# A change to a kernel

A Trainium2 kernel in Tile for eight cores. Each change is traced through the code before it is run; then its result is given, and at the end why.

## The inputs

From the reference program:

~~~python
kernel_name = 'mk_seq_postln_d1_jaxref_r4_91b065'
~~~

The reference program's inputs, by name, type and shape, before any split over the cores:

~~~text
L0_attn_hidden_states: bfloat16 [8, 1024, 256]
L0_attn_Wq: bfloat16 [256, 256]
L0_attn_bq: bfloat16 [256]
L0_attn_Wk: bfloat16 [256, 256]
L0_attn_bk: bfloat16 [256]
L0_attn_Wv: bfloat16 [256, 256]
L0_attn_bv: bfloat16 [256]
L0_attn_Wo: bfloat16 [256, 256]
L0_attn_bo: bfloat16 [256]
L0_ffn_ln1_g: bfloat16 [256]
L0_ffn_ln1_b: bfloat16 [256]
L0_ffn_w1: bfloat16 [1024, 256]
L0_ffn_b1: bfloat16 [1024]
L0_ffn_ln2_g: bfloat16 [1024]
L0_ffn_ln2_b: bfloat16 [1024]
L0_ffn_w2: bfloat16 [256, 1024]
L0_ffn_b2: bfloat16 [256]
~~~

## The kernel

This version passes the check below. Lines that stand in the diff are not repeated here, as marked.

~~~python
from contextlib import ExitStack
import concourse.bass as bass
from concourse import mybir
from concourse.libnrt import (
    PhysicalAddress,
    get_dma_mask_from_physical,
    logical_to_physical_core_id,
)
ACT = mybir.ActivationFunctionType
ALU = mybir.AluOpType
AX = mybir.AxisListType
ENG = mybir.EngineType
BF16 = mybir.dt.bfloat16
F32 = mybir.dt.float32
EPS = 1e-5
CORES = ("core_a", "core_b", "hbm")
def input_shard_spec():
    return {
        "L0_attn_hidden_states": (CORES, None, None),
        "L0_ffn_w1": (CORES, None),
        "L0_ffn_w2": (None, CORES),
        "L0_ffn_ln2_g": (CORES,),
        "L0_ffn_ln2_b": (CORES,),
    }
def kernel(tc, ins, outs):
    nc = tc.nc
    out = outs[0]
    x = ins["L0_attn_hidden_states"]
    PE, DVE, SC, GP = nc.tensor, nc.vector, nc.scalar, nc.gpsimd
    with ExitStack() as ctx:
        cst = ctx.enter_context(tc.tile_pool(name="cst", bufs=1))
        wrk = ctx.enter_context(tc.tile_pool(name="wrk", bufs=3))
        ps_mm = ctx.enter_context(tc.tile_pool(name="psmm", bufs=8, space=bass.MemoryType.PSUM))
        def T(shape, dt, name):
            return cst.tile(shape, dt, name=name)
        def mm():
            return ps_mm.tile([128, 512], F32, name="mmps", tag="mm")
        def tpt():
            return ps_mm.tile([128, 2, 512], BF16, name="tpps", tag="mm")
        po_t = mm
        CHUNKS = [(0, 1), (1, 1), (2, 1), (3, 1), (4, 1), (5, 1), (6, 1), (7, 1)]
        NCH = len(CHUNKS)
        recv = [T([128, 8, n * 256], BF16, "recv%d" % k) for k, (_, n) in enumerate(CHUNKS)]
        sc_all = T([128, 8, 2], F32, "sc_all")
        t1_all = T([128, 8, 2, 128], BF16, "t1_all")
        t2c = T([128, 8, 258], BF16, "t2c")
        DVE.memset(t2c[:, :, 256:257], 1.0 / 1024.0)
        DVE.memset(t2c[:, :, 257:258], -1.0 / 1024.0)
        p4_all = T([128, 8, 4], F32, "p4_all")
        shared = [sc_all[:], t1_all[:], t2c[:], p4_all[:]] + [r[:] for r in recv]
        ctx.enter_context(tc.manual_schedule())
        cc = ctx.enter_context(
            tc.collective(replica_groups=[list(range(8))], shared_outs=shared, sems=4 + NCH))
        sem_sc, sem_t1, sem_t2, sem_p4 = cc.sems[0:4]
        sem_o = cc.sems[4:]
        def peer(arm, r):
            base = arm.logical - arm.logical % 8
            phys = logical_to_physical_core_id(base + r, arm.node_id_4)
            return PhysicalAddress.from_phys(phys, node_id=arm.node_id_4), phys
        def push(arm, dst, src, sem, r):
            pa, phys = peer(arm, r)
            mask = get_dma_mask_from_physical(arm.pa.phys, phys)
            cc.remote_dma(dst, src, remote_sem=sem, pid=pa.pnc, routing_id=pa.rid, dma_engine_mask=mask)
            return bin(mask).count("1")
        def push_all(arm, dst, src, sem):
            near, far = [], []
            cross = 0
            for d in range(8):
                pa, phys = peer(arm, d)
                mask = get_dma_mask_from_physical(arm.pa.phys, phys)
                one = bass.Dst(dst, rid=pa.rid, pnc=pa.pnc, write_sem=sem.sem)
                if mask == 0xFFFF:
                    near.append(one)
                else:
                    far.append(one)
                    cross |= mask
            assert len(near) == 4 and len(far) == 4 and bin(cross).count("1") == 8
            cc.remote_dma_fused([
                bass.RemoteDMATransfer(dma_engine_mask=0xFFFF & ~cross, src=bass.Src(src), dsts=near),
                bass.RemoteDMATransfer(dma_engine_mask=cross, src=bass.Src(src), dsts=far),
            ])
        x_sb = T([128, 8, 256], BF16, "x_sb")
        xv = x[0, :, :].rearrange("(p t) d -> p t d", t=8)
        wn = {nm: T([128, 2, 256], BF16, nm + "_n") for nm in ("Wk", "Wv", "Wq", "Wo")}
# ... lines 85 to 93 stand in the diff
        nc.scalar.dma_start(wsh[:, 256:512].rearrange("p (c h) -> p c h", c=2),
                            ins["L0_ffn_w2"][:, :].rearrange("(c p) h -> p c h", p=128))
        nc.sync.dma_start(x_sb[:, 2:4, :], xv[:, 2:4, :])
        nc.scalar.dma_start(bpad[0:1, 0:256], ins["L0_attn_bk"][:].unsqueeze(0))
        nc.sync.dma_start(x_sb[:, 4:6, :], xv[:, 4:6, :])
        nc.sync.dma_start(x_sb[:, 6:8, :], xv[:, 6:8, :])
        wload(nc.sync, "Wq")
        nc.sync.dma_start(bpad[0:1, 256:512], ins["L0_attn_bq"][:].unsqueeze(0))
        wload(nc.sync, "Wv")
        wload(nc.sync, "Wo")
# ... lines 104 to 111 stand in the diff
        DVE.memset(ones_f[:], 1.0)
        o128 = T([128, 128], BF16, "o128")
        DVE.memset(o128[:], 1.0 / 128.0)
        eps6 = T([128, 1], F32, "eps6")
        DVE.memset(eps6[:], 1e-6)
        eps2 = T([128, 1], F32, "eps2")
        DVE.memset(eps2[:], EPS * EPS)
        inv1024 = T([128, 1], BF16, "inv1024")
        DVE.memset(inv1024[:], 1.0 / 1024.0)
        ident = T([128, 128], BF16, "ident")
        GP.memset(ident[:], 0.0)
        GP.affine_select(out=ident[:], in_=ident[:], compare_op=ALU.not_equal, fill=1.0, base=0,
                         pattern=[[-1, 128]], channel_multiplier=1)
        off = {}
        r0 = 0
        for nm, n in [("L0_attn_bv", 2), ("L0_attn_bo", 2), ("L0_ffn_ln2_g", 1), ("L0_ffn_ln2_b", 1),
                      ("L0_ffn_ln1_g", 2), ("L0_ffn_ln1_b", 2), ("L0_ffn_b1", 8), ("L0_ffn_b2", 2)]:
            nc.sync.dma_start(vrows[r0:r0 + n, :], ins[nm][:].rearrange("(c p) -> c p", p=128))
            off[nm] = r0
            r0 += n
        NV = r0
        hm8 = T([128, 8], BF16, "hm8")
        GP.memset(hm8[:], 1.0)
        GP.affine_select(out=hm8[:], in_=hm8[:], compare_op=ALU.is_ge, fill=0.0, base=0,
                         pattern=[[-16, 8]], channel_multiplier=1)
        GP.affine_select(out=hm8[:], in_=hm8[:], compare_op=ALU.is_ge, fill=0.0, base=15,
                         pattern=[[16, 8]], channel_multiplier=-1)
        dsel = T([128, 1152], BF16, "dsel")
        GP.memset(dsel[:], 0.0)
        wkT = T([128, 2, 256], BF16, "wkT")
        wvT = T([128, 2, 256], BF16, "wvT")
        wqT = T([128, 2, 256], BF16, "wqT")
        woC = T([128, 2, 256], BF16, "woC")
        xT = T([128, 2, 1024], BF16, "xT")
        k_sb = T([128, 8, 256], BF16, "k_sb")
        q_sb = T([128, 2, 1024], BF16, "q_sb")
        def w_transpose(nm, dst, ev):
            tp = tpt()
            for dc in range(2):
                for c in range(2):
                    PE.transpose(tp[:, dc, c * 128:(c + 1) * 128], wn[nm][:, c, dc * 128:(dc + 1) * 128], ident[:])
            ev(dst[:], tp[:, :, 0:256])
        def x_transpose(pr, ev):
            tp = tpt()
            for tt in range(2):
                for dc in range(2):
# ... lines 158 to 164 stand in the diff
            for tt in range(2):
                t = pr * 2 + tt
                sl = slice(t * 128, (t + 1) * 128)
                o = pk[:, tt * 256:(tt + 1) * 256]
# ... lines 169 to 187 stand in the diff
            for tt in range(2):
                t = pr * 2 + tt
                for g in range(2):
                    PE.matmul(ksps[:, g:g + 1], k_sb[:, t, g * 128:(g + 1) * 128], ones[:, 0:1],
                              start=(t == 0 and g == 0), stop=(t == 7), skip_group_check=True)
                for c in range(2):
                    PE.matmul(hps[:, c * 256:(c + 1) * 256], x_sb[:, t, c * 128:(c + 1) * 128], k_sb[:, t, :],
                              start=(t == 0 and c == 0), stop=(t == 7), skip_group_check=True)
        qps = {}
        def q_proj(n, g):
            pq = mm()
            qps[n, g] = pq
            ns = slice(n * 512, (n + 1) * 512)
            gs = slice(g * 128, (g + 1) * 128)
# ... lines 202 to 280 stand in the diff
        bvm = T([128, 2, 128], BF16, "bvm")
        dk = T([128, 2, 128], BF16, "dk")
        r_b = T([128, 2, 256], BF16, "r_b")
# ... lines 284 to 302 stand in the diff
        nthr = T([128, 2], F32, "nthr")
        gd = T([128, 1], F32, "gd")
# ... lines 305 to 316 stand in the diff
            DVE.tensor_scalar(thi[:, sl], w, thr[:, i:i + 1], None, ALU.is_gt)
            DVE.tensor_scalar(tlo[:, sl], w, nthr[:, i:i + 1], None, ALU.is_lt)
            DVE.tensor_tensor(out=tq[:, sl], in0=thi[:, sl], in1=tlo[:, sl], op=ALU.subtract)
        def den(n):
            dn = mm()
            k = 0
            for c in range(4):
                for g in range(2):
                    o = c * 256 + g * 128
                    PE.matmul(dn[:, 0:128], dsel[:, o:o + 128], q_sb[:, g, (n * 4 + c) * 128:(n * 4 + c + 1) * 128],
                              start=(k == 0), stop=(k == 7))
                    k += 1
            return dn
        def den_act(dn):
            ln = wrk.tile([128, 128], F32, name="lnz")
            z = wrk.tile([128, 128], BF16, name="zz")
# ... lines 333 to 397 stand in the diff
                sl = slice((pr * 2 + tt) * 128, (pr * 2 + tt + 1) * 128)
                o = py[pr][:, tt * 256:(tt + 1) * 256]
                PE.matmul(o, o128[:], bocb[:], start=(tt == 0), stop=False, skip_group_check=True)
                for c in range(2):
                    PE.matmul(o, xT[:, c, sl], cmat[:, c, :], start=False, stop=False, skip_group_check=True)
        def y_mm(pr):
            for tt in range(2):
                sl = slice((pr * 2 + tt) * 128, (pr * 2 + tt + 1) * 128)
                o = py[pr][:, tt * 256:(tt + 1) * 256]
                for g in range(2):
                    PE.matmul(o, qn[:, g, sl], m_sb[:, g, :], start=False, stop=(g == 1), skip_group_check=True)
        def yt(t):
            return py[t // 2][:, (t % 2) * 256:(t % 2) * 256 + 256]
        def y_var(t, eng):
            if eng is SC:
                jk = wrk.tile([128, 256], BF16, name="jka")
                SC.activation(jk[:], yt(t), ACT.Square, scale=1.0 / 16.0, accum_out=mv[:, t, 1:2])
# ... lines 415 to 427 stand in the diff
                for i in range(4):
                    PE.transpose(tp[:, 0, i * 128:(i + 1) * 128], hn[:, n * 4 + i, dc * 128:(dc + 1) * 128], ident[:])
                o = hT[:, dc, n * 512:(n + 1) * 512]
                if engs[dc] is SC:
                    SC.activation(o, tp[:, 0, :], ACT.Identity,
                                  scale=col("L0_ffn_ln1_g", dc), bias=col("L0_ffn_ln1_b", dc))
# ... lines 434 to 485 stand in the diff
        g2 = T([128, 8, 1024], BF16, "g2")
        osb = [T([128, n * 256], BF16, "osb%d" % k) for k, (_, n) in enumerate(CHUNKS)]
        nv = T([128, 8], F32, "nv")
        vv = T([128, 8], F32, "vv")
        rs = T([128, 8], F32, "rs")
        sz = T([128, 8], F32, "sz")
        rf = T([128, 8], F32, "rf")
        def ffn1(n, j):
            ns = slice(n * 512, (n + 1) * 512)
            pf = mm()
            for dc in range(2):
                PE.matmul(pf[:], t1_all[:, j, dc, :], hT[:, dc, ns], start=(dc == 0), stop=(dc == 1))
            SC.activation(gT[:, j, ns], pf[:], ACT.Gelu, scale=delta[:, 0:1], bias=col("L0_ffn_b1", j))
        def g_sq(n, j, eng):
            ns = slice(n * 512, (n + 1) * 512)
            if eng is SC:
                SC.activation(g2[:, j, ns], gT[:, j, ns], ACT.Square)
            else:
                eng.tensor_tensor(out=g2[:, j, ns], in0=gT[:, j, ns], in1=gT[:, j, ns], op=ALU.mult)
        po = {}
        def ffn2(t, js):
            if t not in po:
                po[t] = mm()
            p = po[t]
            sl = slice(t * 128, (t + 1) * 128)
            for j in js:
                PE.matmul(p[:, 0:258], gT[:, j, sl], t2c[:, j, 0:258], start=(j == 0), stop=(j == 7), skip_group_check=True)
                PE.matmul(p[:, 258:259], g2[:, j, sl], t2c[:, j, 256:257], start=False, stop=(j == 7), skip_group_check=True)
        zbuf = {}
        def tail_nv(t, p):
            c = slice(t, t + 1)
            DVE.tensor_scalar(nv[:, c], p[:, 256:257], p[:, 257:258], p[:, 258:259], ALU.mult, ALU.add)
            DVE.tensor_scalar(vv[:, c], nv[:, c], EPS, EPS, ALU.add, ALU.max)
            GP.tensor_tensor(out=rs[:, c], in0=vv[:, c], in1=nhalf[:, 0:1], op=ALU.pow)
        def tail_z(t, p):
            c = slice(t, t + 1)
            zbuf[t] = wrk.tile([128, 256], F32, name="zt")
            DVE.scalar_tensor_tensor(out=zbuf[t][:], in0=p[:, 0:256], scalar=rs[:, c], in1=xc[:, t, :],
                                     op0=ALU.mult, op1=ALU.add)
        def tail_sq(t):
            c = slice(t, t + 1)
            jk = wrk.tile([128, 256], F32, name="jk2")
            DVE.tensor_tensor_reduce(out=jk[:], in0=zbuf[t][:], in1=zbuf[t][:], scale=1.0 / 256.0, scalar=EPS,
                                     op0=ALU.mult, op1=ALU.add, accum_out=sz[:, c])
            GP.tensor_tensor(out=rf[:, c], in0=sz[:, c], in1=nhalf[:, 0:1], op=ALU.pow)
        def tail_c(t):
            c = slice(t, t + 1)
            k = [i for i, (a, n) in enumerate(CHUNKS) if a <= t < a + n][0]
            o = (t - CHUNKS[k][0]) * 256
            DVE.tensor_scalar(osb[k][:, o:o + 256], zbuf[t][:], rf[:, c], None, ALU.mult)
        ov = out[:, :, :].rearrange("r (p t) d -> p r t d", t=8)
        def ship(k):
            t0, n = CHUNKS[k]
            ts = slice(t0, t0 + n)
            for arm in tc.SwitchCoreId([ENG.Pool, ENG.SP], n=256):
                r = arm.logical % 8
                if r:
                    push(arm, recv[k][:, r, :], osb[k][:], sem_o[k], 0)
                else:
                    cc.wait_entry_barrier(synchronizes=[recv[k][:]])
                    nc.sync.dma_start(ov[:, 0, ts, :], osb[k][:].rearrange("p (t d) -> p t d", t=n))
                    total = sum(bin(get_dma_mask_from_physical(peer(arm, s)[1], arm.pa.phys)).count("1")
                                for s in range(1, 8))
                    cc.wait_inc(sem_o[k], total, acquire=[recv[k][:]])
                    nc.sync.dma_start(ov[:, 1:8, ts, :], recv[k][:, 1:8, :].rearrange("p r (t d) -> p r t d", t=n))
        def gather_t2():
            DVE.tensor_reduce(out=s4[:], in_=p4_all[:].rearrange("p r f -> p f r"), op=ALU.add, axis=AX.X)
            DVE.scalar_tensor_tensor(out=ccol[:, 0:2], in0=s4[:, 0:2], scalar=delta[:, 1:2],
                                     in1=col("L0_ffn_b2", 0, 2), op0=ALU.mult, op1=ALU.add)
            DVE.tensor_copy(ccol[:, 2:4], s4[:, 2:4])
            pb = mm()
            for qi in range(2):
                for c in range(2):
                    PE.matmul(pb[:, qi * 256:(qi + 1) * 256],
                              ccol[:, qi * 2 + c:qi * 2 + c + 1].to_broadcast([128, 128]), cmat[:, c, :],
                              start=(c == 0), stop=(c == 1))
            DVE.tensor_tensor(out=t2f[:], in0=t2s[:], in1=pb[:, 256:512], op=ALU.subtract)
            DVE.tensor_copy(crow[:], pb[:, 0:256])
            for arm in tc.SwitchCoreId([ENG.Pool], n=256):
# ... lines 565 to 588 stand in the diff
                tail_nv(t, po[t])
            if 0 <= t - 1 < 8:
                tail_z(t - 1, po[t - 1])
                tail_sq(t - 1)
            if 0 <= t - 2 < 8:
                tail_c(t - 2)
                for k, (t0, n) in enumerate(CHUNKS):
# ... lines 596 to 604 stand in the diff
                if jj == 7:
                    tail(t)
        while todo:
            t, jj = todo.pop(0)
            ffn2(t, [jj])
            if jj == 7:
                tail(t)
        for t in range(4, 8):
            ffn2(t, range(8))
            tail(t)
        tail(8)
        tail(9)
~~~

## The check

Each version is built for the chip and then run in the instruction-level simulator with its race detector on. The run must end, and the outputs must be finite and agree with the reference within bounds. A version can fail by a data race, a semaphore race, a deadlock, NaN or inf, wrong values, a read of memory that it has not written, or a refusal by the build. The simulator fills memory that was never written with NaN and refuses most reads of bytes that still belong to an earlier tile. Tile gives a tile its slot at its first write; tiles of one tag take their slots in the order in which the code first writes them, while other ready work may be reordered; a deadlock over slots is found when the kernel is built. The race detector takes semaphore waits and drains, with what follows from them, as order. Queue order serves between TensorE's matmuls and transposes, except in the row-tile case below; on another engine it does not order a compute instruction's write after an earlier compute instruction's read, whatever the distance. It also counts as data races, when nothing orders them, two engines on one PSUM bank and 32-partition quadrant, reads included; two matmuls from different row tiles of one tiling mode into one bank and quadrant; and two Pool instructions in which different Q7 cores both read or both write the same 16 partitions, the cores being counted from each operand's start partition. A wait on an engine's compute instruction covers its earlier compute instructions. Most reads of SBUF or PSUM bytes last written under another tensor's name are refused, padding included.

## Change 1, to the kernel above

~~~diff
--- before.py
+++ after.py
@@ -85,9 +85,10 @@
         wsh = T([128, 512], BF16, "wsh")
         def wload(eng, nm):
             eng.dma_start(wn[nm][:], ins["L0_attn_" + nm][:, :].rearrange("(c p) d -> p c d", p=128))
+        warm = T([128, 128], BF16, "warm")
+        DVE.memset(warm[:], 0.0)
         bpad = T([128, 512], BF16, "bpad")
         DVE.memset(bpad[:], 0.0)
-        DVE.memset(bpad[32:33, :], 1.0)
         wload(nc.scalar, "Wk")
         nc.sync.dma_start(x_sb[:, 0:2, :], xv[:, 0:2, :])
         nc.sync.dma_start(wsh[:, 0:256], ins["L0_ffn_w1"][:, :])
@@ -104,8 +105,6 @@
         SC.preload_act_table_set("natural_log_exp_and_others")
         vrows = T([128, 128], BF16, "vrows")
         DVE.memset(vrows[:], 0.0)
-        warm = T([128, 128], BF16, "warm")
-        DVE.memset(warm[:], 0.0)
         ones = T([128, 512], BF16, "ones")
         DVE.memset(ones[:], 1.0)
         ones_f = T([128, 128], F32, "ones_f")
@@ -158,7 +157,7 @@
                     PE.transpose(tp[:, dc, tt * 128:(tt + 1) * 128],
                                  x_sb[:, pr * 2 + tt, dc * 128:(dc + 1) * 128], ident[:])
             ev(xT[:, :, pr * 256:(pr + 1) * 256], tp[:, :, 0:256])
-        kps, fe = {}, {}
+        kps, fr, fe = {}, {}, {}
         def k_proj(pr):
             pk = mm()
             kps[pr] = pk
@@ -169,19 +168,21 @@
                 PE.matmul(o, xT[:, 0, sl], wkT[:, 0, :], start=True, stop=False)
                 PE.matmul(o, xT[:, 1, sl], wkT[:, 1, :], start=False, stop=False)
                 PE.matmul(o, ones[:, 0:128], bpad[:, 0:256], start=False, stop=True)
-        def feat_exp(key, p, eng):
-            r = wrk.tile([128, 512], F32, name="fr")
+        def f_relu(key, p, eng):
+            fr[key] = wrk.tile([128, 512], F32, name="fr")
+            if eng is SC:
+                SC.activation(fr[key][:], p[:], ACT.Relu, scale=-1.0)
+            else:
+                DVE.tensor_scalar(fr[key][:], p[:], 0.0, -1.0, ALU.min, ALU.mult)
+        def f_exp(key):
             fe[key] = wrk.tile([128, 512], BF16, name="fe")
-            if eng is SC:
-                SC.activation(r[:], p[:], ACT.Relu, scale=-1.0, bias=ones_f[:, 0:1])
-            else:
-                DVE.tensor_scalar(r[:], p[:], 1.0, -1.0, ALU.min, ALU.add)
-            SC.activation(fe[key][:], r[:], ACT.Exp, scale=-1.0 if eng is SC else 1.0)
-        def k_exp(pr, eng=SC):
-            feat_exp(pr, kps[pr], eng)
+            SC.activation(fe[key][:], fr[key][:], ACT.Exp, scale=-1.0)
+        def f_max(key, p, o):
+            DVE.scalar_tensor_tensor(out=o, in0=p[:], scalar=1.0, in1=fe[key][:], op0=ALU.add, op1=ALU.max)
+        def k_relu(pr, eng=SC):
+            f_relu(pr, kps[pr], eng)
         def k_max(pr):
-            DVE.tensor_tensor(out=k_sb[:, pr * 2:pr * 2 + 2, :].rearrange("p t d -> p (t d)"), in0=fe[pr][:],
-                              in1=kps[pr][:], op=ALU.max)
+            f_max(pr, kps[pr], k_sb[:, pr * 2:pr * 2 + 2, :].rearrange("p t d -> p (t d)"))
         hps = mm()
         ksps = mm()
         def h_acc(pr):
@@ -202,79 +203,24 @@
             for dc in range(2):
                 PE.matmul(pq[:], wqT[:, dc, gs], xT[:, dc, ns], start=(dc == 0), stop=False)
             PE.matmul(pq[:], bpad[:, 256 + g * 128:256 + (g + 1) * 128], ones[:], start=False, stop=True)
-        def q_exp(n, g, eng=SC):
-            feat_exp((n, g), qps[n, g], eng)
+        def q_relu(n, g, eng=SC):
+            f_relu((n, g), qps[n, g], eng)
         def q_max(n, g):
-            DVE.tensor_tensor(out=q_sb[:, g, n * 512:(n + 1) * 512], in0=fe[n, g][:],
-                              in1=qps[n, g][:], op=ALU.max)
-        wps = mm()
-        for _ in range(24):
-            PE.matmul(wps[:, 0:128], warm[:], warm[:], start=True, stop=True)
+            f_max((n, g), qps[n, g], q_sb[:, g, n * 512:(n + 1) * 512])
         absum = T([128, 2], F32, "absum")
         junk = T([128, 256], BF16, "junk")
         sc_send = T([128, 2], F32, "sc_send")
-        w_transpose("Wk", wkT, DVE.tensor_copy)
-        x_transpose(0, DVE.tensor_copy)
-        for i in range(2):
-            SC.activation(junk[:], wsh[:, i * 256:(i + 1) * 256], ACT.Abs, accum_out=absum[:, i:i + 1])
-        x_transpose(1, DVE.tensor_copy)
-        k_proj(0)
-        pa = mm()
-        PE.matmul(pa[:, 0:2], ones_f[:], absum[:], start=True, stop=True)
-        DVE.tensor_copy(sc_send[:], pa[:, 0:2])
-        for arm in tc.SwitchCoreId([ENG.Pool], n=256):
-            push_all(arm, sc_all[:, arm.logical % 8, :], sc_send[:], sem_sc)
-        x_transpose(2, DVE.tensor_copy)
-        k_proj(1)
-        x_transpose(3, DVE.tensor_copy)
-        k_exp(0)
-        k_proj(2)
-        k_exp(1)
-        k_max(0)
-        k_proj(3)
-        k_exp(2)
-        k_max(1)
-        k_exp(3)
         cmat = T([128, 2, 256], BF16, "cmat")
-        GP.memset(cmat[:], -1.0 / 256.0)
-        for c in range(2):
-            GP.affine_select(out=cmat[:, c, :], in_=cmat[:, c, :], compare_op=ALU.not_equal,
-                             fill=1.0 - 1.0 / 256.0, base=c * 128, pattern=[[-1, 256]], channel_multiplier=1)
         hm = T([128, 8, 16], BF16, "hm")
-        GP.tensor_copy(hm[:], hm8[:].unsqueeze(2).to_broadcast([128, 8, 16]))
         hmf = hm[:].rearrange("p a b -> p (a b)")
         emat = T([128, 4, 16, 16], BF16, "emat")
-        GP.tensor_copy(emat[:], ident[:].rearrange("p (c r) -> p c r", r=32)[:, :, 0:16].unsqueeze(3)
-                       .to_broadcast([128, 4, 16, 16]))
         emv = emat[:].rearrange("p c (g b) i -> p c g (b i)", g=2)
         nhalf = T([128, 8], F32, "nhalf")
-        GP.memset(nhalf[:], -0.5)
-        w_transpose("Wq", wqT, DVE.tensor_copy)
-        h_acc(0)
-        k_max(2)
-        q_proj(0, 0)
-        q_exp(0, 0)
-        h_acc(1)
-        k_max(3)
         cols = T([128, 32], F32, "cols")
         bocol = T([128, 2], BF16, "bocol")
         lnb = T([128, 1], BF16, "lnb")
         def col(nm, i=0, n=1):
             return cols[:, off[nm] + i:off[nm] + i + n]
-        q_proj(0, 1)
-        q_exp(0, 1)
-        h_acc(2)
-        w_transpose("Wv", wvT, SC.copy)
-        tpv = tpt()
-        PE.transpose(tpv[:, 0, 0:128], vrows[:], ident[:])
-        DVE.tensor_copy(cols[:], tpv[:, 0, 0:32])
-        h_acc(3)
-        q_proj(1, 0)
-        pwo = mm()
-        for dc in range(2):
-            for c in range(2):
-                PE.matmul(pwo[:, dc * 256:(dc + 1) * 256], wn["Wo"][:, c, dc * 128:(dc + 1) * 128], cmat[:, c, :],
-                          start=(c == 0), stop=(c == 1))
         ksum = T([128, 2], F32, "ksum")
         h_sb = T([128, 2, 256], BF16, "h_sb")
         kvm = T([128, 2, 128], BF16, "kvm")
@@ -284,19 +230,6 @@
         m_sb = T([128, 2, 256], BF16, "m_sb")
         qn = T([128, 2, 1024], BF16, "qn")
         bocb = T([128, 256], BF16, "bocb")
-        for g in range(2):
-            GP.tensor_scalar(bvm[:, g, :], hmf, col("L0_attn_bv", g), None, ALU.mult)
-        q_max(0, 0)
-        DVE.tensor_copy(ksum[:], ksps[:, 0:2])
-        SC.copy(h_sb[:, 0, :], hps[:, 0:256])
-        DVE.tensor_copy(h_sb[:, 1, :], hps[:, 256:512])
-        SC.copy(woC[:].rearrange("p c d -> p (c d)"), pwo[:])
-        for g in range(2):
-            DVE.tensor_scalar(
-                dsel[:].rearrange("p (c r) -> p c r", r=288)[:, :, g * 136:g * 136 + 8],
-                hm8[:].unsqueeze(1).to_broadcast([128, 4, 8]), ksum[:, g:g + 1], None, ALU.mult)
-        q_max(0, 1)
-        cc.wait_inc(sem_sc, 64, acquire=[sc_all[:]])
         s2 = T([128, 2], F32, "s2")
         delta = T([128, 2], F32, "delta")
         thr = T([128, 2], F32, "thr")
@@ -305,12 +238,28 @@
         thi = T([128, 512], BF16, "thi")
         tlo = T([128, 512], BF16, "tlo")
         tq = T([128, 512], BF16, "tq")
+        t1s = T([128, 2, 128], BF16, "t1s")
+        t2s = T([128, 256], BF16, "t2s")
+        t2raw = T([128, 256], BF16, "t2raw")
+        p4s = T([128, 4], F32, "p4s")
+        hn = T([128, 8, 256], BF16, "hn")
+        xc = T([128, 8, 256], F32, "xc")
+        hT = T([128, 2, 1024], BF16, "hT")
+        st = T([128, 8, 6], F32, "st")
+        mv = T([128, 8, 2], F32, "mv")
+        rin = T([128, 2, 8], F32, "rin")
+        rr = T([128, 2, 8], F32, "rr")
+        rho = T([128, 8], F32, "rho")
+        s4 = T([128, 4], F32, "s4")
+        ccol = T([128, 4], BF16, "ccol")
+        crow = T([128, 256], F32, "crow")
+        t2f = T([128, 256], BF16, "t2f")
+        py = {}
         def scales():
             DVE.tensor_reduce(out=s2[:], in_=sc_all[:].rearrange("p r f -> p f r"), op=ALU.add, axis=AX.X)
             DVE.tensor_scalar(thr[:], s2[:], 0.5 / 262144.0, 0.5e-5, ALU.mult, ALU.max)
             DVE.tensor_scalar(nthr[:], s2[:], -0.5 / 262144.0, -0.5e-5, ALU.mult, ALU.min)
             DVE.tensor_scalar(delta[:], s2[:], 1.0 / 262144.0, 1e-5, ALU.mult, ALU.max)
-            DVE.tensor_tensor(out=gd[:], in0=col("L0_ffn_ln2_g"), in1=delta[:, 1:2], op=ALU.mult)
         def quant(i):
             sl = slice(i * 256, (i + 1) * 256)
             w = wsh[:, sl]
@@ -333,65 +282,15 @@
             SC.activation(ln[:], dn[:, 0:128], ACT.Ln, bias=eps6[:])
             SC.activation(z[:], ln[:], ACT.Exp, scale=-1.0)
             return z
-        def normq(n, z):
+        def normq(n, z, pr):
+            zb = mm()
             for g in range(2):
-                zb = mm()
-                for c in range(4):
-                    PE.matmul(zb[:, c * 128:(c + 1) * 128], emv[:, c, g, :], z[:], start=True, stop=True)
-                ns = slice(n * 512, (n + 1) * 512)
-                DVE.tensor_tensor(out=qn[:, g, ns], in0=q_sb[:, g, ns], in1=zb[:], op=ALU.mult)
-        pkv = mm()
-        for g in range(2):
-            gs = slice(g * 128, (g + 1) * 128)
-            for dc in range(2):
-                PE.matmul(pkv[:, gs], wvT[:, dc, gs], h_sb[:, dc, gs], start=(dc == 0), stop=(dc == 1))
-        for g in range(2):
-            DVE.tensor_tensor(out=kvm[:, g, :], in0=pkv[:, g * 128:(g + 1) * 128], in1=hmf, op=ALU.mult)
-        pr_ = mm()
-        for g in range(2):
-            PE.matmul(pr_[:, g * 256:(g + 1) * 256], bvm[:, g, :], woC[:, g, :], start=True, stop=True)
-        SC.copy(r_b[:].rearrange("p g d -> p (g d)"), pr_[:])
-        dn0 = den(0)
-        z0 = den_act(dn0)
-        for g in range(2):
-            DVE.tensor_scalar(dk[:, g, :], ident[:], ksum[:, g:g + 1], None, ALU.mult)
-        pm = mm()
-        for g in range(2):
-            PE.matmul(pm[:, g * 256:(g + 1) * 256], kvm[:, g, :], woC[:, g, :], start=True, stop=False)
-            PE.matmul(pm[:, g * 256:(g + 1) * 256], dk[:, g, :], r_b[:, g, :], start=False, stop=True)
-        scales()
-        quant(0)
-        normq(0, z0)
-        SC.copy(m_sb[:].rearrange("p g d -> p (g d)"), pm[:])
-        q_exp(1, 0)
-        q_proj(1, 1)
-        q_exp(1, 1)
-        DVE.tensor_copy(bocol[:], col("L0_attn_bo", 0, 2))
-        DVE.tensor_copy(lnb[:], col("L0_ffn_ln2_b"))
-        t1s = T([128, 2, 128], BF16, "t1s")
-        t2s = T([128, 256], BF16, "t2s")
-        t2raw = T([128, 256], BF16, "t2raw")
-        p4s = T([128, 4], F32, "p4s")
-        tp = tpt()
-        for dc in range(2):
-            PE.transpose(tp[:, dc, 0:128], tq[:, dc * 128:(dc + 1) * 128], ident[:])
-        pbo = mm()
-        for c in range(2):
-            PE.matmul(pbo[:, 0:256], bocol[:, c:c + 1].to_broadcast([128, 128]), cmat[:, c, :], start=(c == 0), stop=(c == 1))
-        SC.copy(bocb[:], pbo[:, 0:256])
-        DVE.tensor_copy(t1s[:], tp[:, :, 0:128])
-        quant(1)
-        for arm in tc.SwitchCoreId([ENG.Pool], n=256):
-            push_all(arm, t1_all[:, arm.logical % 8, :, :], t1s[:], sem_t1)
-        hn = T([128, 8, 256], BF16, "hn")
-        xc = T([128, 8, 256], F32, "xc")
-        hT = T([128, 2, 1024], BF16, "hT")
-        st = T([128, 8, 6], F32, "st")
-        mv = T([128, 8, 2], F32, "mv")
-        lnv = T([128, 4], F32, "lnv")
-        rin = T([128, 2, 8], F32, "rin")
-        rr = T([128, 2, 8], F32, "rr")
-        py = {}
+                for cc_ in range(2):
+                    o = g * 256 + cc_ * 128
+                    PE.matmul(zb[:, o:o + 128], emv[:, pr * 2 + cc_, g, :], z[:], start=True, stop=True)
+            ns = slice(n * 512 + pr * 256, n * 512 + (pr + 1) * 256)
+            DVE.tensor_tensor(out=qn[:, :, ns], in0=q_sb[:, :, ns], in1=zb[:].rearrange("p (g t) -> p g t", g=2),
+                              op=ALU.mult)
         def y_pre(pr):
             py[pr] = mm()
             for tt in range(2):
@@ -415,13 +314,11 @@
             else:
                 DVE.bn_stats(st[:, t, :], yt(t))
                 DVE.bn_aggr(mv[:, t, :], st[:, t, :])
-        def r_in(i, ts):
-            if i == 0:
-                DVE.tensor_scalar(rin[:, 0, ts], mv[:, ts, 1], EPS, None, ALU.add)
+        def y_norm(t, eng):
+            if eng is SC:
+                SC.activation(hn[:, t, :], yt(t), ACT.Identity, scale=rr[:, 1, t:t + 1])
             else:
-                DVE.tensor_scalar(rin[:, 1, ts], mv[:, ts, 1], 1.0 + EPS, EPS * EPS, ALU.mult, ALU.add)
-        def y_norm(t):
-            DVE.tensor_scalar(hn[:, t, :], yt(t), rr[:, 1, t:t + 1], None, ALU.mult)
+                DVE.tensor_scalar(hn[:, t, :], yt(t), rr[:, 1, t:t + 1], None, ALU.mult)
         def h_tr(n, engs):
             for dc in range(2):
                 tp = tpt()
@@ -434,52 +331,167 @@
                 else:
                     DVE.tensor_scalar(o, tp[:, 0, :], col("L0_ffn_ln1_g", dc), col("L0_ffn_ln1_b", dc),
                                       ALU.mult, ALU.add)
-        s4 = T([128, 4], F32, "s4")
-        ccol = T([128, 4], BF16, "ccol")
-        cmb = T([128, 256], BF16, "cmb")
-        crow = T([128, 256], F32, "crow")
-        t2f = T([128, 256], BF16, "t2f")
-        def x1_res(n):
-            for t in range(n * 4, n * 4 + 4):
-                DVE.scalar_tensor_tensor(out=xc[:, t, :], in0=yt(t), scalar=rr[:, 0, t:t + 1], in1=crow[:],
-                                         op0=ALU.mult, op1=ALU.add)
+        def r_pow(ts):
+            n = ts.stop - ts.start
+            DVE.tensor_scalar(rin[:, 1, ts], mv[:, ts, 1], 1.0 + EPS, EPS * EPS, ALU.mult, ALU.add)
+            GP.tensor_tensor(out=rr[:, 1, ts], in0=rin[:, 1, ts], in1=nhalf[:, 0:n], op=ALU.pow)
+        def rho_pow(ts):
+            n = ts.stop - ts.start
+            DVE.tensor_scalar(rin[:, 0, ts], mv[:, ts, 1], EPS, None, ALU.add)
+            GP.tensor_tensor(out=rr[:, 0, ts], in0=rin[:, 0, ts], in1=nhalf[:, 0:n], op=ALU.pow)
+            GP.tensor_tensor(out=rho[:, ts], in0=rin[:, 1, ts], in1=rr[:, 1, ts], op=ALU.mult)
+            GP.tensor_tensor(out=rho[:, ts], in0=rho[:, ts], in1=rr[:, 0, ts], op=ALU.mult)
+        def x1_res(t):
+            GP.scalar_tensor_tensor(out=xc[:, t, :], in0=hn[:, t, :], scalar=rho[:, t:t + 1], in1=crow[:],
+                                    op0=ALU.mult, op1=ALU.add)
+        wps = mm()
+        for _ in range(20):
+            PE.matmul(wps[:, 0:128], warm[:], warm[:], start=True, stop=True)
+        w_transpose("Wk", wkT, DVE.tensor_copy)
+        x_transpose(0, DVE.tensor_copy)
+        for i in range(2):
+            SC.activation(junk[:], wsh[:, i * 256:(i + 1) * 256], ACT.Abs, accum_out=absum[:, i:i + 1])
+        x_transpose(1, DVE.tensor_copy)
+        k_proj(0)
+        pa = mm()
+        PE.matmul(pa[:, 0:2], ones_f[:], absum[:], start=True, stop=True)
+        DVE.tensor_copy(sc_send[:], pa[:, 0:2])
+        for arm in tc.SwitchCoreId([ENG.Pool], n=256):
+            push_all(arm, sc_all[:, arm.logical % 8, :], sc_send[:], sem_sc)
+        cc.wait_inc(sem_sc, 64, acquire=[sc_all[:]])
+        x_transpose(2, DVE.tensor_copy)
+        k_relu(0)
+        k_proj(1)
+        k_relu(1)
+        f_exp(0)
+        x_transpose(3, DVE.tensor_copy)
+        k_proj(2)
+        k_relu(2)
+        f_exp(1)
+        k_max(0)
+        k_proj(3)
+        k_relu(3)
+        f_exp(2)
+        f_exp(3)
+        GP.memset(cmat[:], -1.0 / 256.0)
+        for c in range(2):
+            GP.affine_select(out=cmat[:, c, :], in_=cmat[:, c, :], compare_op=ALU.not_equal,
+                             fill=1.0 - 1.0 / 256.0, base=c * 128, pattern=[[-1, 256]], channel_multiplier=1)
+        GP.tensor_copy(hm[:], hm8[:].unsqueeze(2).to_broadcast([128, 8, 16]))
+        GP.tensor_copy(emat[:], ident[:].rearrange("p (c r) -> p c r", r=32)[:, :, 0:16].unsqueeze(3)
+                       .to_broadcast([128, 4, 16, 16]))
+        GP.memset(nhalf[:], -0.5)
+        w_transpose("Wq", wqT, DVE.tensor_copy)
+        k_max(1)
+        q_proj(0, 0)
+        q_relu(0, 0)
+        f_exp((0, 0))
+        h_acc(0)
+        w_transpose("Wv", wvT, DVE.tensor_copy)
+        h_acc(1)
+        q_proj(0, 1)
+        k_max(2)
+        q_relu(0, 1)
+        f_exp((0, 1))
+        scales()
+        h_acc(2)
+        k_max(3)
+        pwo = mm()
+        for dc in range(2):
+            for c in range(2):
+                PE.matmul(pwo[:, dc * 256:(dc + 1) * 256], wn["Wo"][:, c, dc * 128:(dc + 1) * 128], cmat[:, c, :],
+                          start=(c == 0), stop=(c == 1))
+        SC.copy(woC[:].rearrange("p c d -> p (c d)"), pwo[:])
+        h_acc(3)
+        tpv = tpt()
+        PE.transpose(tpv[:, 0, 0:128], vrows[:], ident[:])
+        DVE.tensor_copy(cols[:], tpv[:, 0, 0:32])
+        for g in range(2):
+            GP.tensor_scalar(bvm[:, g, :], hmf, col("L0_attn_bv", g), None, ALU.mult)
+        quant(0)
+        DVE.tensor_copy(ksum[:], ksps[:, 0:2])
+        SC.copy(h_sb[:, 0, :], hps[:, 0:256])
+        DVE.tensor_copy(h_sb[:, 1, :], hps[:, 256:512])
+        tp = tpt()
+        for dc in range(2):
+            PE.transpose(tp[:, dc, 0:128], tq[:, dc * 128:(dc + 1) * 128], ident[:])
+        for g in range(2):
+            DVE.tensor_scalar(
+                dsel[:].rearrange("p (c r) -> p c r", r=288)[:, :, g * 136:g * 136 + 8],
+                hm8[:].unsqueeze(1).to_broadcast([128, 4, 8]), ksum[:, g:g + 1], None, ALU.mult)
+        DVE.tensor_copy(bocol[:], col("L0_attn_bo", 0, 2))
+        q_max(0, 0)
+        q_proj(1, 0)
+        q_relu(1, 0)
+        f_exp((1, 0))
+        pbo = mm()
+        for c in range(2):
+            PE.matmul(pbo[:, 0:256], bocol[:, c:c + 1].to_broadcast([128, 128]), cmat[:, c, :], start=(c == 0), stop=(c == 1))
+        SC.copy(bocb[:], pbo[:, 0:256])
+        pkv = mm()
+        for g in range(2):
+            gs = slice(g * 128, (g + 1) * 128)
+            for dc in range(2):
+                PE.matmul(pkv[:, gs], wvT[:, dc, gs], h_sb[:, dc, gs], start=(dc == 0), stop=(dc == 1))
+        q_max(0, 1)
+        DVE.tensor_copy(t1s[:], tp[:, :, 0:128])
+        for arm in tc.SwitchCoreId([ENG.Pool], n=256):
+            push_all(arm, t1_all[:, arm.logical % 8, :, :], t1s[:], sem_t1)
+        for g in range(2):
+            DVE.tensor_tensor(out=kvm[:, g, :], in0=pkv[:, g * 128:(g + 1) * 128], in1=hmf, op=ALU.mult)
+        pr_ = mm()
+        for g in range(2):
+            PE.matmul(pr_[:, g * 256:(g + 1) * 256], bvm[:, g, :], woC[:, g, :], start=True, stop=True)
+        SC.copy(r_b[:].rearrange("p g d -> p (g d)"), pr_[:])
+        dn0 = den(0)
+        z0 = den_act(dn0)
+        for g in range(2):
+            DVE.tensor_scalar(dk[:, g, :], ident[:], ksum[:, g:g + 1], None, ALU.mult)
+        pm = mm()
+        for g in range(2):
+            PE.matmul(pm[:, g * 256:(g + 1) * 256], kvm[:, g, :], woC[:, g, :], start=True, stop=False)
+            PE.matmul(pm[:, g * 256:(g + 1) * 256], dk[:, g, :], r_b[:, g, :], start=False, stop=True)
+        SC.copy(m_sb[:].rearrange("p g d -> p (g d)"), pm[:])
         y_pre(0)
+        quant(1)
+        normq(0, z0, 0)
+        normq(0, z0, 1)
         y_pre(1)
+        q_proj(1, 1)
+        q_relu(1, 1)
+        f_exp((1, 1))
+        SC.preload_act_table_set("gelu_and_others")
+        DVE.tensor_tensor(out=gd[:], in0=col("L0_ffn_ln2_g"), in1=delta[:, 1:2], op=ALU.mult)
+        DVE.tensor_copy(lnb[:], col("L0_ffn_ln2_b"))
         y_mm(0)
-        y_mm(1)
-        q_max(1, 0)
-        q_max(1, 1)
         p2 = mm()
         for c in range(2):
             PE.matmul(p2[:, 0:256], tq[:, 256 + c * 128:256 + (c + 1) * 128], cmat[:, c, :], start=(c == 0), stop=(c == 1))
-        for t in (0, 2):
-            y_var(t, SC)
-        for t in (1, 3):
-            y_var(t, DVE)
-        z1 = den_act(den(1))
-        SC.activation(lnv[:], mv[:, 0:4, 1], ACT.Ln, scale=1.0 + EPS, bias=eps2[:])
-        SC.activation(rr[:, 1, 0:4], lnv[:], ACT.Exp, scale=-0.5)
-        r_in(0, slice(0, 4))
-        GP.tensor_tensor(out=rr[:, 0, 0:4], in0=rin[:, 0, 0:4], in1=nhalf[:, 0:4], op=ALU.pow)
+        y_mm(1)
         SC.activation(t2s[:], p2[:, 0:256], ACT.Identity, scale=gd[:])
         SC.copy(t2raw[:], p2[:, 0:256])
-        SC.preload_act_table_set("gelu_and_others")
+        q_max(1, 0)
         pp = mm()
         for c in range(2):
             PE.matmul(pp[:, c:c + 1], t2raw[:, c * 128:(c + 1) * 128], lnb[:], start=True, stop=True)
         for c in range(2):
             PE.matmul(pp[:, 2 + c:3 + c], t2s[:, c * 128:(c + 1) * 128], inv1024[:], start=True, stop=True)
-        for t in range(4):
-            y_norm(t)
+        y_pre(2)
+        y_pre(3)
+        y_var(0, SC)
+        y_var(1, DVE)
+        r_pow(slice(0, 2))
+        y_var(2, SC)
+        y_var(3, DVE)
+        r_pow(slice(2, 4))
         DVE.tensor_copy(p4s[:], pp[:, 0:4])
         for arm in tc.SwitchCoreId([ENG.Pool], n=256):
             push_all(arm, p4_all[:, arm.logical % 8, :], p4s[:], sem_p4)
-        h_tr(0, (DVE, DVE))
-        y_pre(2)
-        y_pre(3)
-        normq(1, z1)
-        y_mm(2)
-        y_mm(3)
+        for t in range(4):
+            y_norm(t, (SC, DVE)[t % 2])
+        h_tr(0, (SC, DVE))
+        q_max(1, 1)
+        rho_pow(slice(0, 4))
         cc.wait_inc(sem_t1, 64, acquire=[t1_all[:]])
         cc.wait_inc(sem_p4, 64, acquire=[p4_all[:]])
         gT = T([128, 8, 1024], BF16, "gT")
@@ -565,24 +577,40 @@
                 push_all(arm, t2c[:, arm.logical % 8, 0:256], t2f[:], sem_t2)
             cc.wait_inc(sem_t2, 64, acquire=[t2c[:]])
         ffn1(0, 0)
+        dn1 = den(1)
+        zr = T([128, 128], F32, "zr")
+        z1 = T([128, 128], BF16, "z1")
+        DVE.tensor_scalar(zr[:], dn1[:, 0:128], 1e-6, None, ALU.add)
+        DVE.reciprocal(out=zr[:], in_=zr[:])
+        DVE.tensor_copy(z1[:], zr[:])
         ffn1(0, 1)
+        normq(1, z1, 0)
+        y_mm(2)
+        normq(1, z1, 1)
+        gather_t2()
+        ffn1(0, 2)
+        y_mm(3)
+        for t in (4, 5):
+            y_var(t, DVE)
+        r_pow(slice(4, 6))
+        ffn1(0, 3)
+        for t in (6, 7):
+            y_var(t, DVE)
+        r_pow(slice(6, 8))
+        for j in range(4, 6):
+            ffn1(0, j)
         for t in range(4, 8):
-            y_var(t, DVE)
-        r_in(0, slice(4, 8))
-        r_in(1, slice(4, 8))
-        gather_t2()
-        GP.tensor_tensor(out=rr[:, 1, 4:8], in0=rin[:, 1, 4:8], in1=nhalf[:, 0:4], op=ALU.pow)
-        GP.tensor_tensor(out=rr[:, 0, 4:8], in0=rin[:, 0, 4:8], in1=nhalf[:, 0:4], op=ALU.pow)
-        x1_res(0)
-        for t in range(4, 8):
-            y_norm(t)
-        for j in range(2, 6):
-            ffn1(0, j)
-        h_tr(1, (DVE, DVE))
-        x1_res(1)
+            y_norm(t, DVE)
+        rho_pow(slice(4, 8))
+        for t in range(8):
+            x1_res(t)
         for j in range(6, 8):
             ffn1(0, j)
-        for j in range(8):
+        g_sq(0, 0, SC)
+        g_sq(0, 1, SC)
+        h_tr(1, (DVE, DVE))
+        ffn1(1, 0)
+        for j in range(2, 8):
             g_sq(0, j, DVE)
         def tail(t):
             if t < 8:
@@ -596,9 +624,11 @@
                     if t0 + n - 1 == t - 2:
                         ship(k)
         todo = [(t, j) for t in range(4) for j in range(8)]
+        g_sq(1, 0, SC)
         for j, m in enumerate((0, 4, 4, 4, 4, 4, 4, 4)):
-            ffn1(1, j)
-            g_sq(1, j, SC if j % 2 else DVE)
+            if j:
+                ffn1(1, j)
+                g_sq(1, j, SC if j % 2 else DVE)
             for _ in range(m):
                 t, jj = todo.pop(0)
                 ffn2(t, [jj])
~~~

### Trace

1. The hunks, in order.
- `warm` and its memset move up; the `bpad[32:33, :]` row of 1.0 goes.
- `fr` becomes a dict; `feat_exp` splits into `f_relu` and `f_exp`, and `f_max` takes over the maximum in `k_max` and `q_max` (wrk tags `fr` and `fe`, three slots each).
- The old main sequence is removed and rebuilt below the helpers, using PSUM tag `mm` (8 banks).
- `scales` loses `gd`. `normq` takes `pr` and uses one bank.
- `y_norm` takes an engine. `r_in` becomes `r_pow`/`rho_pow`. `x1_res` moves to Pool and reads `hn`, `rho`. `lnv` and `cmb` go.
- The `sem_sc` wait moves up to follow its push.
- `z1` now comes from a DVE reciprocal, through new tiles `zr`, `z1`.
- The FFN part is reordered; `ffn1(1, 0)` and `g_sq(1, 0)` leave their loop, the latter going from DVE to SC.

2. Does the feature map survive the loss of row 32? Before, `ones` times `bpad` added bias + 1, so p was k + 1, the exponent was min(p, 1) - 1 and the maximum was taken with p. Now p is k: the relu gives max(-k, 0), or on DVE min(k, 0) times -1, the same number. `ACT.Exp, scale=-1.0` gives exp(min(k, 0)), and `op0=ALU.add, op1=ALU.max` takes max(k + 1, fe). Both forms agree. `f_max` has one PSUM input, `p`, with `fe` in SBUF, which VectorE accepts.

3. Do the `fr`/`fe` slots run dry? `fe` first writes run 0, 1, 2, 3, (0,0), (0,1), (1,0), (1,1). The fourth needs `k_max(0)`, written before `f_exp(2)`. The fifth needs `k_max(1)`, before `q_proj(0, 0)`. The sixth needs `k_max(2)`, before `q_relu(0, 1)`. The seventh needs `k_max(3)` and the eighth `q_max(0, 0)`; both stand earlier. `fr` frees at each `f_exp`: before `k_relu(3)` asks for a fourth, `f_exp(0)` has been written. No cycle.

4. Do the eight `mm` slots suffice? Live tiles are counted at first writes.
- At `h_acc(0)`: kps 2 and 3, qps(0,0), `ksps`, `hps`, so 5. The Wv transpose makes 6 and goes; qps(0,1) makes 6 again. `k_max(2)` and `k_max(3)` leave 4; `pwo` and `tpv` each reach 5.
- After `ksum` and `h_sb`: the two q tiles. Adding `tp`, qps(1,0), `pbo`, `pkv` and taking away qps(0,0) stays at or below 4.
- At `y_pre(3)`: py 0 to 3, qps(1,1) and `pp`, so 6. `p4s` frees `pp`; `h_tr(0)` needs at most two more, so 7 at worst.
- py 0 and 1 end at `y_norm(3)`, since `x1_res` no longer reads `yt`. Then py 2 and 3 plus pf, dn1, zb and pb stay under eight.
No first write waits on a release written later.

5. Is `normq` indexed rightly? For n = 0, pr = 0, g = 1, cc_ = 1, o = 384 and the selector is chunk 1 of head half 1, so the columns are tokens 128 to 255. The view `p (g t)` gives [128, 2, 256], matching `qn[:, :, 0:256]`. For n = 1, pr = 1, tokens are 768 to 1023, chunks 2 and 3. `y_mm(2)` reads tokens 512 to 767 after `normq(1, z1, 0)`; `y_mm(3)` follows the second. Each matmul has its own columns and `start=True, stop=True`; the Trainium skill's PSUM page says a first matmul clears bits and not data, so earlier columns keep their values.

6. Does the DVE reciprocal change `z1`? Rows with a denominator give 1/(dn + 1e-6), as Ln and Exp did. Unselected rows give about 1e6, finite in BF16, and meet zeros in `emat`. `zr` is written by the add before the in-place reciprocal, then copied to `z1`. `den(1)` reads both q halves after `q_max(1, 0)` and `q_max(1, 1)`. No NaN source.

7. Is anything read before it is written? `scales` runs before `cols` exists, but its `gd` line is gone; `gd` now follows the `tpv` copy and precedes the `t2s` activation. `lnb` precedes `pp`. `cmat`, `hm`, `emat` and `nhalf` are written before `pwo`, `bvm`, `normq` and `r_pow`. `k_max(pr)` precedes each `h_acc(pr)`: 0 and 1 before theirs, 2 and 3 directly before. `crow` is written in `gather_t2`, ahead of every `x1_res`. In `mv`, only column 1 is read, and both `y_var` arms write it.

8. Is the residual still right? With v the variance, `rin[:, 1]` is v(1+e)+e², `rr[:, 1]` its inverse root. `rho` is rin1 · rr1 · rr0, that is sqrt(rin1)/sqrt(v+e). `hn` is y · rr1, so `hn · rho` is y · rr0, the old term. `hn` in BF16 adds a relative rounding near 0.4 % at most, comparable to the BF16 output. All eight `rho` entries come from `rho_pow` 0:4 and 4:8, after their `r_pow` parts.

9. Are the new engine placements legal and ordered? `GP.scalar_tensor_tensor` has `hn`, `rho`, `crow` and `xc`, all SBUF, with full partition ranges from 0, so each Q7 core stays on its own 16 partitions. The Trainium skill does not say that Pool lacks this operation; that remains the least certain item. `y_norm(0, SC)` and `y_norm(1, DVE)` read one bank of `py[0]`: a collision if unordered, but Tile serialises two engines on one bank of one tensor. `h_tr(0, (SC, DVE))` uses two separate tiles.

10. Activation tables: every Exp and Ln, including `f_exp((1, 1))` and `den_act(dn0)`, stands before the gelu preload. After it come Identity, copy, Square and Gelu. Square was already used beside Gelu; identity and copy are named as filler of every set by the Trainium skill's ScalarE page. That hazard is absent.

11. Does the earlier `sem_sc` wait block? Each core writes its `push_all` before `cc.wait_inc(sem_sc, 64, ...)`, and that push takes its data from its own core's `wsh` and `ones_f`, through `absum`, `pa` and `sc_send`. No core's push hangs on a peer's wait. The count 64 and the acquired buffer are unchanged. `t1` and `p4` pushes precede their waits, and `gather_t2` still follows both.

12. FFN coverage: `g_sq(0, j)` covers 0, 1 on SC and 2 to 7 on DVE. For n = 1, j = 0 is done outside and `if j:` does 1 to 7. `ffn1(1, 0)` follows `h_tr(1)`, whose `hn` 4 to 7 are normalised. `todo` pops 28 of 32 within the loop, the rest after. Every product is formed once, before its matmul.

13. Weighing: no printed line yields a race, a starved slot or an unwritten read. The riskiest new access is the SC/DVE pair on one `py` bank, closed by the same-bank serialisation; the Pool `scalar_tensor_tensor` leaves a small chance of refusal. The forecast is a pass.

Verdict before the run: it passes the check (chance of passing: 81 in 100).

### Result

The version was refused by the build.

~~~text
ValueError: I-1720: Engine Pool is invalid for TensorScalarPtr instruction. Must be DVE. A scalar_tensor_tensor runs only on the Vector engine (DVE), and the compiler refuses the program. Use nc.vector.scalar_tensor_tensor
~~~

## Trying a fix

The message refuses a TensorScalarPtr instruction on Engine Pool: a scalar_tensor_tensor runs only on DVE. The change sets this off in `x1_res`, whose call went from `DVE.scalar_tensor_tensor` to `GP.scalar_tensor_tensor`. Step 9 left its legality open and step 13 kept a small chance of refusal. The refusal concerns the instruction and its engine, so SBUF operands and full partition ranges cannot rescue it. The other printed scalar_tensor_tensor calls, in `f_max`, `tail_z` and `gather_t2`, already use DVE. The Pool `tensor_scalar` for `bvm` also stood in the passing kernel. The repair must supply the same multiply and add on an accepted engine. Changing the engine alone retains the new operands `hn` and `rho`, so `yt` stays unread here and the early release of the `py` banks is kept.

~~~diff
--- before.py
+++ after.py
@@ -343,6 +343,6 @@
             GP.tensor_tensor(out=rho[:, ts], in0=rho[:, ts], in1=rr[:, 0, ts], op=ALU.mult)
         def x1_res(t):
-            GP.scalar_tensor_tensor(out=xc[:, t, :], in0=hn[:, t, :], scalar=rho[:, t:t + 1], in1=crow[:],
-                                    op0=ALU.mult, op1=ALU.add)
+            DVE.scalar_tensor_tensor(out=xc[:, t, :], in0=hn[:, t, :], scalar=rho[:, t:t + 1], in1=crow[:],
+                                     op0=ALU.mult, op1=ALU.add)
         wps = mm()
         for _ in range(20):
~~~

The eight residual operations become the form that the message asks for, and no other printed Pool call is a scalar_tensor_tensor. Their inputs `hn`, `rho` and `crow` are all produced earlier, and Tile orders the Pool and ScalarE writes before the DVE reads. No tile, slot or semaphore count is added. What remains is a fault that the early refusal hid, in the rebuilt order or in the rounding through `hn`. A pass is expected. Chance of passing: 85 in 100.

The patched version passed the check.

The run confirms that the build accepts `x1_res` on DVE and that the rebuilt order and the rounding through `hn` pass the check; it did not run on a chip. The patch cures the fault with no order added. It gives up one part of the change, the residual on Pool, and keeps the new operands. Splitting it into Pool `tensor_scalar` and `tensor_tensor`, forms already issued there, might keep that part; no run tested it.

## Why change 1 failed

The rule that decides the case comes from the message: the fused scalar_tensor_tensor is accepted on the Vector engine only. Before the change `x1_res` issued it there, reading `yt(t)` in PSUM. Taking `hn` in SBUF instead met Pool's lack of PSUM access, but not the limit on the instruction itself.

On a chip. The build refuses this version, so no program exists and nothing reaches a chip.

The trace in hindsight. Step 9 reached the line and let it through. It tested `GP.scalar_tensor_tensor` for memory space and start partitions only, and took a supposed silence about the operation as permission. The printed code gave a warning: the kernel before the change issues `scalar_tensor_tensor` only as `DVE.`, while its printed Pool compute work is `memset`, `affine_select`, `tensor_copy`, `tensor_scalar` and `tensor_tensor`. The change introduces the one fused two-operation form on Pool. That pattern hints at the limit; the message states it. Step 13 named the instruction but put it below the SC/DVE pair on one `py` bank, which step 9 had already closed. The rest of the rebuilt order held: the patched version passed with one call's engine altered.

Step 7 is loose where it puts `k_max` 2 and 3 "directly before" their `h_acc`: `q_relu(0, 1)`, `f_exp((0, 1))` and `scales()` stand between the first pair, and the `pwo` matmuls and their copy between the second. The order that the step rests on holds.

To carry over. When a change moves an instruction from `nc.vector` to `nc.gpsimd`, check that Pool accepts that very instruction, besides its operands' memory; `scalar_tensor_tensor` is DVE only.
